# A change to a kernel

A Trainium2 kernel in Tile. Each change is traced through the code before it is run; then its result is given, and at the end why.

## The inputs

From the reference program:

~~~python
kernel_name = 'mk_cond_seq_d1_seqx_r2_a43de0'
~~~

The reference program's inputs, by name, type and shape:

~~~text
x: float32 [16, 512, 512]
cond_1024: float32 [16, 512]
mask_BxSxSx11_ik0: int32 [16, 512, 512, 11]
L0_cond_W_self: float32 [512, 1024]
L0_cond_b_self: float32 [512]
L0_cond_w_bias: float32 [11]
L0_cond_b_bias: float32 []
L0_cond_Wq: float32 [2, 512, 512]
L0_cond_bq: float32 [2, 512]
L0_cond_Wk: float32 [2, 512, 512]
L0_cond_bk: float32 [2, 512]
L0_cond_Wout: float32 [2, 16, 32, 512]
L0_cond_bout: float32 [2, 512]
~~~

## The kernel

This version passes the check below. Parts that the changes do not touch are left out, as marked.

~~~python
from contextlib import ExitStack
import concourse.bass as bass
import concourse.tile as tile
from concourse import mybir
from concourse._compat import with_exitstack
F32 = mybir.dt.float32
I32 = mybir.dt.int32
AF = mybir.ActivationFunctionType
ALU = mybir.AluOpType
AX = mybir.AxisListType
P = 128
NEG = -9000000000000000.0
@with_exitstack
def gat_kernel(
    ctx: ExitStack,
    tc: tile.TileContext,
    xT,
    xn,
    xkvT,
    qT,
    adj,
    wsT,
# ... lines 23 to 33 left out
):
    nc = tc.nc
    B, F, N = xT.shape
    NG, L = adj.shape[4], adj.shape[5]
    H, DH = 16, 32
    C = F // P
    HL = P // DH
    NT = N // P
    BM = B * NG
    S = 2 * NG
    W = H * S
    ND = NG - 1
    WD = H * 2 * ND
    R = P // HL
    ORDERED = [(2 * j + k, 2 * a + l) for j, l in ((0, 0), (1, 0), (1, 1), (0, 1)) for k in range(2) for a in range(2)]
    HA = 2
    RA = P // HA
    HH = H // HA
    UW = WD // C
    FW = W // C
    NH = N // 2
    NE = NG // 2
    HN = NH - NE
    HF = F // 2
    MW = 16
    RW = NG - MW
    SCALE = float(1.0 / DH**0.5)
    PSUM = bass.MemoryType.PSUM
    DRAM = bass.MemoryType.DRAM
    const = ctx.enter_context(tc.tile_pool(name="const", bufs=1))
    dram = ctx.enter_context(tc.tile_pool(name="dram", bufs=1, space=DRAM))
    load = ctx.enter_context(tc.tile_pool(name="load", bufs=2))
    sfp = ctx.enter_context(tc.tile_pool(name="sfp", bufs=3))
    msk = ctx.enter_context(tc.tile_pool(name="msk", bufs=2))
    acc = {}
    own = ctx.enter_context(tc.tile_pool(name="ps_own", bufs=1, space=PSUM))
    ps_v, ps_u = (own.tile([P, 512], F32, name=f"ps_{n}") for n in "vu")
    def bank(name, at=0):
        if at % C > 1:
            return (ps_u, ps_v)[at % C - 2]
        return acc["pool"].tile([P, 512], F32, tag="acc", name=name)
    ctx.enter_context(tc.manual_schedule())
    ws_v = const.tile([P, C, F], F32, name="ws_v")
    ws_s = const.tile([P, 4, 2, F // 2], F32, name="ws_s")
    qw = const.tile([P, C, B], F32, name="qw")
    bo = const.tile([P, C], F32, name="bo")
    wb_sb = const.tile([P, L], F32, name="wb_sb")
    bb_sb = const.tile([P, 1], F32, name="bb_sb")
    kvn = const.tile([P, C, BM], F32, name="kvn")
    qd = const.tile([P, 2, B], F32, name="qd")
    g0 = const.tile([P, C * C, UW], F32, name="g0")
    zero = const.tile([P, P], F32, name="zero")
    cq_d = dram.tile([B, H, 2, NG], F32, name="cq_d")
    vw_d = dram.tile([2, C, BM, P], F32, name="vw_d")
    bd_d = dram.tile([C, B, 32, 2, P], F32, name="bd_d")
    g_d = dram.tile([C * C, P, B - 2, WD // C], F32, name="g_d")
    g1_d = dram.tile([C * C, P, WD // C], F32, name="g1_d")
    nz_d = dram.tile([B, N], F32, name="nz_d")
    xs, xns, rss, adjs, nzs, sfs, cqs, vds = {}, {}, {}, {}, {}, {}, {}, {}
    wts, outs, held, sf_ps, conds, prods, both = {}, {}, [None] * 3, {}, {}, {}, {}
    sums, us, soft_w, diffs = {}, {}, {}, {}
    gs = {0: g0}
    def load_x(b, ks):
        if b not in xs:
            own = {"tag": "x", "bufs": 3} if b % C < C - 1 else {"tag": "x3", "bufs": 1}
            xs[b] = (load if b % C < C - 1 else xsum).tile([P, C, N], F32, name=f"x{b}", **own)
        at = slice(ks[0], ks[-1] + 1)
        nc.sync.dma_start(xs[b][:, at], xT[b].rearrange("(c p) n -> p c n", p=P)[:, at])
    def load_xn(b, h):
        t = xns[b, h] = load.tile([P, 2, F], F32, tag="xn", name=f"xn{b}_{h}")
        nc.sync.dma_start(t, xn[b].rearrange("(p j) f -> p j f", j=4)[:, 2 * h : 2 * h + 2])
    def load_adj(b, h):
        if b not in adjs:
            adjs[b] = load.tile([P, C, S * L], I32, tag="adj", name=f"adj{b}", bufs=1)
        at = bass.ts(h, 2)
        nc.sync.dma_start(adjs[b][:, at], adj[b, :, at].rearrange("p t d m l -> p t (d m l)"))
    def load_cq(b):
        cqs[b] = load.tile([P, HA, FW], F32, tag="cq", name=f"cq{b}", bufs=1)
        for a in range(HA):
            nc.sync.dma_start(
                cqs[b][bass.ts(a, RA)].rearrange("p h m -> p (h m)"),
                cq_d[b : b + 1, bass.ts(a, HH)].rearrange("b h d m -> b (h d m)").partition_broadcast(RA),
            )
    def load_keys(b, n):
        src = g1_d if b == 1 else g_d[:, :, b - 2]
        at = bass.ts(n, C)
        nc.sync.dma_start(gs[b % 2][:, at], src.rearrange("x p w -> p x w")[:, at])
    def load_values(b):
        vds[b] = work.tile([P, HA, 2, P], F32, tag="vd", name=f"vd{b}")
        for q in range(HL):
            nc.sync.dma_start(
                vds[b][bass.ts(q, 32)].rearrange("p c i w -> p c (i w)"),
                bd_d[bass.ts(q // HA, HA), b].rearrange("c r i w -> r c (i w)"),
            )
    def clear_blocks(_):
        nc.sync.dma_start(
            bd_d[:, :, :, 1].rearrange("c b r w -> (c b r) w").rearrange("(n p) w -> p n w", p=P),
            zero.unsqueeze(1).to_broadcast([P, C * B * 32 // P, P]),
        )
    def value_blocks():
        return bd_d.rearrange("c b r i w -> (c b) r i w"), vw_d.rearrange("d c (b m) w -> d (c b) m w", m=NG)
    def blocks(_):
        bb, vv = value_blocks()
        for d in range(2):
            nc.sync.dma_start(bb[:, bass.ts(d, MW), 0], vv[d, :, :MW])
    def shared_blocks(_):
        bb, vv = value_blocks()
        for e in range(HL):
            for d in range(2):
                at, w = e * 2 * RW + d * RW, bass.ts(e, DH)
                nc.sync.dma_start(bb[:, at : at + RW, 1, w], vv[d, :, MW:, w])
    def row_sum(b, j):
        if b not in rss:
            rss[b] = msk.tile([P, 4], F32, tag="rs", name=f"rs{b}")
        t = xns[b, j // 2]
        nc.scalar.activation(t[:, j % 2], t[:, j % 2], AF.Identity, accum_out=rss[b][:, j : j + 1])
    def row_flag(b):
        t = held[0] = msk.tile([P, 4], F32, tag="nz4", name=f"nz4_{b}")
        nc.gpsimd.tensor_scalar(t, rss[b], 0.0, 0.0, ALU.is_equal, ALU.is_equal)
    def store_nz(b):
        nc.sync.dma_start(nz_d[b].rearrange("(p j) -> p j", j=4), held[0])
    def load_nz(b):
        nzs[b] = load.tile([P, N], F32, tag="nz", name=f"nz{b}")
        nc.sync.dma_start(nzs[b], nz_d[b : b + 1].partition_broadcast(P))
    def row_sums(b):
        t = rss[b] = load.tile([P, 2, F], F32, tag="xn", name=f"rx{b}")[:, 0]
        nc.gpsimd.tensor_add(t, xs[b][:, 0], xs[b][:, 1])
        for k in range(2, C):
            nc.gpsimd.tensor_add(t, t, xs[b][:, k])
    def row_flags(b):
        ps = bank(f"ps_nz{b}", 3)
        nc.tensor.matmul(ps[:, :N], ones, rss[b], start=True, stop=True)
        nzs[b] = load.tile([P, N], F32, tag="nz", name=f"nz{b}")
        nc.vector.tensor_scalar(nzs[b], ps[:, :N], 0.0, None, ALU.not_equal)
    def half(l):
        return slice(l * NH + NE, (l + 1) * NH)
    def self_feat(b, f, h, parts, to=None):
        for i, ks in parts:
            if (i, ks[0]) == (0, 0):
# ... lines 173 to 184 left out
    def self_copy(b, f, h):
        ps = sf_ps.pop((b, f, h))
        for i in range(2):
            nc.vector.scalar_tensor_tensor(
                sfs[b][:, 2 * f + i, half(h)], nzs[b][:, half(h)], qw[:, 2 * f + i, b : b + 1],
                ps[:, bass.ts(i, HN)], ALU.mult, ALU.add,
            )
    def weight_sums():
        (a11, a12), (a21, a22) = [[ws_v[:, 2 * j : 2 * j + 2, bass.ts(i, HF)] for j in range(2)] for i in range(2)]
        s1, s2, s3, s4 = (ws_s[:, i] for i in range(4))
        nc.gpsimd.tensor_add(s1, a21, a22)
        nc.gpsimd.tensor_sub(s2, s1, a11)
        nc.gpsimd.tensor_sub(s3, a11, a21)
        nc.gpsimd.tensor_sub(s4, a12, s2)
    def new_self(b):
        sfs[b] = sfp.tile([P, C, N], F32, tag="sf", name=f"sf{b}")
        nc.scalar.copy(
            sfs[b].rearrange("p c (l n) -> p c l n", l=2)[:, :, :, :NE],
            kvn[:, :, bass.ts(b, NG)].rearrange("p c (l n) -> p c l n", l=2),
        )
    def x_block(b, j, l):
        return xs[b][:, 2 * j : 2 * j + 2, half(l)]
    def x_sum(b, n):
        t = sums[b, n] = xsum.tile([P, 2, HN], F32, tag=f"t{n}", name=f"t{b}_{n}")
        one, two = {
            1: lambda: (x_block(b, 0, 1), x_block(b, 0, 0)),
            2: lambda: (x_block(b, 1, 1), sums[b, 1]),
            3: lambda: (x_block(b, 1, 1), x_block(b, 0, 1)),
            4: lambda: (x_block(b, 1, 0), sums[b, 2]),
        }[n]()
        nc.gpsimd.tensor_sub(t, one, two)
    def side(t):
        return t[:, : 2 * HN].rearrange("p (i n) -> p i n", i=2)
# ... lines 218 to 228 left out
        to = ps_v if n in (2, 3, 5) else ps_u
# ... lines 230 to 241 left out
    def feature_copy(b, n):
        t = us[b, n] = xsum.tile([P, 2, HN], F32, tag=f"f{n}", name=f"f{b}_{n}")
        nc.scalar.copy(t, side(ps_u))
    def feature_second(b):
        t = us[b, 2] = xsum.tile([P, 2, HN], F32, tag="f2", name=f"f{b}_2")
        for i in range(2):
            nc.vector.scalar_tensor_tensor(
                t[:, i], nzs[b][:, half(1)], qd[:, i, b : b + 1], ps_u[:, bass.ts(i, HN)], ALU.mult, ALU.add
            )
    def feature_third(b):
        for i in range(2):
            nc.vector.scalar_tensor_tensor(
                sfs[b][:, 2 + i, half(0)], nzs[b][:, half(0)], qw[:, 2 + i, b : b + 1],
                ps_u[:, bass.ts(i, HN)], ALU.mult, ALU.add,
            )
    def feature_seed(b, f):
        for i in range(2):
            nc.scalar.activation(
                ps_v[:, bass.ts(i, HN)], nzs[b][:, half(f)], AF.Copy, scale=qw[:, 2 * f + i, b : b + 1]
            )
    def feature_join(b, f, l, n):
        nc.vector.tensor_add(sfs[b][:, 2 * f : 2 * f + 2, half(l)], side(ps_v), us.pop((b, n)))
    def label_sums(b):
        if b not in prods:
            prods[b] = msk.tile([P, C * S, L + 1], F32, tag="prod", name=f"prod{b}", bufs=1)
        return prods[b]
    def labels(b, rows=slice(0, C * S)):
        return adjs[b].rearrange("p t (m l) -> p (t m) l", l=L)[:, rows]
    def first_mask_mul(h):
        rows = bass.ts(h, 2 * S)
        p = label_sums(0)[:, rows, :L]
        nc.scalar.copy(p, labels(0, rows))
        nc.gpsimd.tensor_mul(p, p, wb_sb.unsqueeze(1).to_broadcast([P, 2 * S, L]))
    def first_mask_count(h):
        rows = bass.ts(h, 2 * S)
        mask_count(0, rows)
        mask_bias(0, rows)
    def first_mask_sum(h):
        mask_sum(0, bass.ts(h, 2 * S))
    def mask_mul(b):
        for l in range(L):
            nc.scalar.activation(label_sums(b)[:, :, l], labels(b)[:, :, l], AF.Copy, scale=wb_sb[:, l : l + 1])
    def mask_count(b, rows=slice(0, C * S)):
        if b not in conds:
            conds[b] = msk.tile([P, C * S], F32, tag="cond", name=f"cond{b}", bufs=1)
        nc.vector.tensor_reduce(conds[b][:, rows], labels(b, rows), AX.X, ALU.add)
    def mask_bias(b, rows=slice(0, C * S)):
        nc.gpsimd.tensor_scalar(label_sums(b)[:, rows, L], conds[b][:, rows], 0.0, NEG, ALU.is_le, ALU.mult)
    def mask_sum(b, rows=slice(0, C * S)):
        if rows.start == 0:
            sums[b, "mask"] = msk.tile([P, C * S], F32, tag="add", name=f"add{b}", bufs=1)
        nc.vector.tensor_reduce(sums[b, "mask"][:, rows], prods[b][:, rows], AX.X, ALU.add)
    def mask_spread(b, units=(0, 1), halves=range(HA)):
        at = slice(units[0], units[-1] + 1)
        if b not in both:
            both[b] = msk.tile([P, 2, C, S], F32, tag="both", name=f"both{b}")
        for a in halves:
            for g in range(HA):
                to = both[b].rearrange("p i (y x) m -> p i y x m", x=HA)[bass.ts(a, RA), at, :, g]
                of = sums[b, "mask"].rearrange("p (i y m) -> p i y m", i=2, m=S)[bass.ts(g, RA), at]
                nc.scalar.copy(to, of)
    def grid(t):
        return t.rearrange("p b (x s) -> p (b x) s", s=NH)[:, :, :FW]
    def by_head(t):
        return t.rearrange("p j (e m) -> p j e m", m=S)
    def mask_of(b, i):
        return both[b][:, i].unsqueeze(2).to_broadcast([P, C, HL, S])
    def over_groups(t):
        return t.unsqueeze(1).to_broadcast([P, C, FW])
    def key_block(b, n):
        return gs[b % 2][:, bass.ts(n, C)].rearrange("p (k a) w -> p k a w", a=HA)
    def self_block(b, i, j):
        return sfs[b][:, 2 * j : 2 * j + 2, bass.ts(i, NH)]
    def key_sum(b, n):
        t = sums[b, "t", n] = xsum.tile([P, 2, HA, UW], F32, tag=f"k{n}", name=f"k{b}_{n}")
        op, one, two = {
            2: (nc.gpsimd.tensor_add, lambda: key_block(b, 3), lambda: key_block(b, 0)),
            1: (nc.gpsimd.tensor_sub, lambda: key_block(b, 2), lambda: sums[b, "t", 2]),
            4: (nc.gpsimd.tensor_sub, lambda: key_block(b, 1), lambda: sums[b, "t", 2]),
        }[n]
        op(t, one(), two())
    def self_sum(b, n):
        t = sums[b, "s", n] = xsum.tile([P, 2, NH], F32, tag=f"s{n}", name=f"s{b}_{n}")
        op, one, two = {
            1: (nc.gpsimd.tensor_add, lambda: self_block(b, 1, 0), lambda: self_block(b, 1, 1)),
            2: (nc.gpsimd.tensor_sub, lambda: sums[b, "s", 1], lambda: self_block(b, 0, 0)),
            3: (nc.gpsimd.tensor_sub, lambda: self_block(b, 0, 0), lambda: self_block(b, 1, 0)),
            4: (nc.gpsimd.tensor_sub, lambda: self_block(b, 0, 1), lambda: sums[b, "s", 2]),
        }[n]
        op(t, one(), two())
    def score_product(b, n):
        rows, keys, to = {
# ... lines 334 to 336 left out
            4: (lambda: self_block(b, 1, 1), lambda: sums[b, "t", 4], ps_a),
            5: (lambda: sums[b, "s", 1], lambda: sums[b, "t", 1], ps_e),
            6: (lambda: sums[b, "s", 2], lambda: sums[b, "t", 2], ps_a),
            7: (lambda: sums[b, "s", 3], lambda: key_block(b, 3), ps_a),
        }[n]
        rows, keys, to = rows(), keys(), grid(to).rearrange("p j (x m) -> p j x m", m=NG)
        for k in range(2):
            for j in range(C):
                for a in range(HA):
                    nc.tensor.matmul(
                        to[bass.ts(a, RA), j, :, 1:], rows[:, k, bass.ts(j, RA)],
                        keys[:, k, a].rearrange("p (x m) -> p x m", m=ND),
                        start=False, stop=k == 1, skip_group_check=True,
                    )
    def seed_scores(b):
        nc.scalar.copy(grid(ps_a), over_groups(cqs[b][:, 0]))
    def seed_masks(b):
        nc.scalar.copy(by_head(grid(ps_w)), mask_of(b, 0))
    def seed_rest(b):
        nc.scalar.copy(grid(ps_e), over_groups(diffs[b]))
    def bias_difference(b):
        t = diffs[b] = load.tile([P, FW], F32, tag="cqd", name=f"cqd{b}", bufs=1)
        nc.gpsimd.tensor_sub(t, cqs[b][:, 1], cqs[b][:, 0])
    def score_part(b, n):
        return xsum.tile([P, C, FW], F32, tag=f"u{n}", name=f"u{b}_{n}")
    def first_part(b):
        us[b, "1"] = score_part(b, 1)
        nc.scalar.copy(us[b, "1"], grid(ps_a))
    def masked_part(b, n):
        us[b, str(n)] = score_part(b, n)
        nc.vector.tensor_add(by_head(us[b, str(n)]), by_head(grid(ps_a)), mask_of(b, n - 2))
    def unit(b, i, l):
        t = soft_w[b, i, l] = soft.tile([P, C, FW], F32, tag=f"s{i}{l}", name=f"s{b}_{i}{l}", bufs=1)
        if (i, l) == (1, 0):
            nc.vector.tensor_add(by_head(t), by_head(grid(ps_a)), mask_of(b, 1))
        else:
            n, of = {(0, 0): ("1", ps_w), (0, 1): ("2", ps_e), (1, 1): ("3", ps_e)}[i, l]
            nc.vector.tensor_add(t, grid(of), us.pop((b, n)))
    def rows_of(b, i, l):
        return soft_w[b, i, l].rearrange("p j (x m) -> p (j x) m", m=NG)
    def maximum(i, l):
        bank, at = {(0, 0): (ps_w, 0), (1, 0): (ps_a, 0), (1, 1): (ps_a, 1), (0, 1): (ps_e, 0)}[i, l]
        return bank[:, 0, bass.ds(FW + at * 32, 32)]
    def unit_max(b, i, l):
        nc.vector.tensor_reduce(maximum(i, l), rows_of(b, i, l), AX.X, ALU.max)
    def unit_sub(b, i, l):
        t = rows_of(b, i, l)
        nc.vector.tensor_sub(t, t, maximum(i, l).unsqueeze(2).to_broadcast([P, 32, NG]))
    def unit_exp(b, i, l):
        t = soft_w[b, i, l].rearrange("p j w -> p (j w)")
        nc.scalar.activation(t, t, AF.Exp)
    def unit_sum(b, i, l):
        sm = us[b, "sum", i, l] = soft.tile([P, 32], F32, tag=f"sm{i}{l}", name=f"sm{b}_{i}{l}", bufs=1)
        nc.vector.tensor_reduce(sm, rows_of(b, i, l), AX.X, ALU.add)
        nc.vector.reciprocal(sm, sm)
    def unit_normal(b, i, l):
        t = rows_of(b, i, l)
        nc.gpsimd.tensor_mul(t, t, us.pop((b, "sum", i, l)).unsqueeze(2).to_broadcast([P, 32, NG]))
    def unit_turn(b, i, l):
        if b not in wts:
            wts[b] = work.tile([P, 2, HA, W], F32, tag="wt", name=f"wt{b}", bufs=2)
        t = rows_of(b, i, l)
        nc.vector.transpose(wts[b][:, i, l, : W * 4 // 5], t[:, :, :MW])
        nc.vector.transpose(wts[b][:, i, l, W * 4 // 5 :], t[:, :, MW:])
    def turned(t):
        return t.rearrange("p (x g n) -> p g x n", g=HA, n=32)
    def out_banks(a, c):
        return (ps_w, ps_e)[a][:, :, bass.ts(c, NH)].rearrange("p g (x n) -> p g x n", n=32)
    def seed_out(b, a):
        for c in range(HA):
            n = a * HA + c
            nc.scalar.activation(out_banks(a, c), turned(sfs[b][:, n]), AF.Identity, bias=bo[:, n : n + 1])
    def attend(b):
        heads = wts[b][:, :, :, : W * 4 // 5].rearrange("p i l (j e n) -> p i l j e n", j=C, n=32)
        ends = wts[b][:, :, :, W * 4 // 5 :].rearrange("p i l (j n) -> p i l j n", n=32)
        def mm(q, c, to, lhs, rhs):
            a, g = q // HA, q % HA
            nc.tensor.matmul(
                (ps_w, ps_e)[a][to, g, bass.ts(c, NH)].rearrange("p (i j n) -> p i j n", i=2, n=32), lhs, rhs,
                start=False, stop=True, skip_group_check=True,
            )
        for c in range(HA):
            for q in range(HL):
                r = bass.ts(q, 32)
                mm(q, c, slice(0, P), vds[b][r, c, 1], ends[r, :, c])
        for c in range(HA):
            for e in range(HL):
# ... lines 424 to 426 left out
    def relu(b, a):
        outs[b, a] = work.tile([P, HA, N], F32, tag=f"o{a}", name=f"o{b}_{a}")
        for c in range(HA):
            nc.scalar.activation(turned(outs[b, a][:, c]), out_banks(a, c), AF.Relu)
    def residual(b, c):
        t = outs[b, c // HA][:, c % HA]
        nc.gpsimd.tensor_add(t, t, xs[b][:, c])
    def store(b, c):
        nc.sync.dma_start(out[b, bass.ts(c, P)], outs[b, c // HA][:, c % HA])
    with tc.tile_pool(name="setup", bufs=1) as sp, tc.tile_pool(
        name="ps_acc", bufs=2, space=PSUM
    ) as acc["pool"], tc.tile_pool(name="ps_s", bufs=2, space=PSUM) as ps_s:
        wo_sb = sp.tile([P, 2, C, F], F32, name="wo_sb")
        kvT = sp.tile([P, C, BM], F32, name="kvT")
        wq_sb = sp.tile([P, 2, C, F], F32, name="wq_sb")
        khD = sp.tile([P, 2 * C, B * ND], F32, name="khD")
        q_sb = sp.tile([P, C, B], F32, name="q_sb")
        sel = sp.tile([P, B], F32, name="sel")
        bs_sb = sp.tile([P, C], F32, name="bs_sb")
        bk_sb = sp.tile([P, 2, C], F32, name="bk_sb")
        bq_sb = sp.tile([P, 2, C], F32, name="bq_sb")
        bo_sb = sp.tile([P, 2, C], F32, name="bo_sb")
        bqw = sp.tile([P, 2, C], F32, name="bqw")
        bqbd = sp.tile([P, 2, C, DH], F32, name="bqbd")
        ones = sp.tile([P, P], F32, name="ones")
        br_sb = sp.tile([P, F], F32, name="br_sb")
        ws_q = load.tile([P, C, F], F32, tag="x", name="ws_q", bufs=3)
        wk_sb = [sfp.tile([P, C, F], F32, tag="sf", name=f"wk{d}") for d in range(2)]
        with tc.tile_pool(name="setup_k", bufs=1) as sk:
            xkv = sk.tile([P, C, BM], F32, name="xkv")
            nzk = sk.tile([P, BM], F32, name="nzk")
            rsk = sk.tile([P, BM], F32, name="rsk")
            nc.vector.memset(ones, 1.0)
            ps_q = ps_s.tile([P, 2, 512], F32, tag="s", name="ps_q4")
# ... lines 461 to 464 left out
            for k in range(C):
# ... lines 466 to 468 left out
                )
            warm = bank("ps_warm")
            for _ in range(7):
                nc.tensor.matmul(warm[:, :P], ones, ones, start=True, stop=True)
            def rows(sb, src, queue=nc.sync):
                queue.dma_start(sb, src.rearrange("(c p) f -> p c f", p=P))
            def kv_rows(k, queue=nc.sync):
                rows(xkv[:, k : k + 1], xkvT[bass.ts(k, P)])
                rows(ws_v[:, k : k + 1], wsT[bass.ts(k, P)], queue)
            kv_rows(0, nc.scalar)
            kv_rows(1, nc.scalar)
            nc.scalar.dma_start(bs_sb, b_self)
            nc.scalar.dma_start(bk_sb, bk)
            nc.sync.dma_start(q_sb, qT)
            rows(ws_q, wsT[F:])
            kv_rows(2)
# ... lines 485 to 487 left out
            for d in range(2):
                rows(wq_sb[:, d], wq[d])
            nc.sync.dma_start(br_sb, b_row.partition_broadcast(P))
            load_x(0, range(C))
            nc.sync.dma_start(wb_sb, w_bias.partition_broadcast(P))
            load_adj(0, 0)
            nc.sync.dma_start(bq_sb, bq)
            nc.sync.dma_start(bb_sb, b_bias.partition_broadcast(P))
            nc.sync.dma_start(bo_sb, bout)
            for d in range(2):
                rows(wo_sb[:, d], woT[d])
# ... lines 499 to 501 left out
            for k in range(2, C):
                nc.gpsimd.tensor_add(rsk, rsk, xkv[:, k])
            kv_ps = [bank(f"ps_kv{fc}", fc) for fc in range(C)]
            def kv_terms(fc, k):
                for a in range(HL):
                    nc.tensor.matmul(
                        kv_ps[fc][bass.ts(a, R), :BM], ws_v[:, k, bass.ds(fc * P + a * R, R)], xkv[:, k],
                        start=(k == 0), stop=(k == C - 1),
                    )
# ... lines 511 to 513 left out
            for k in range(C):
                nc.tensor.matmul(
                    ps_q[bass.ds(k * DH, B), 0], q_sb[:, k], ws_q[:, k], start=True, stop=True
                )
            q4 = sk.tile([P, F], F32, name="q4")
# ... lines 519 to 521 left out
            nc.tensor.matmul(ps_q[:, 1, :BM], ones, rsk, start=True, stop=True)
            nc.vector.tensor_scalar(nzk, ps_q[:, 1, :BM], 0.0, None, ALU.not_equal)
            ps = ps_s.tile([P, 2, 512], F32, tag="s", name="ps_q")
            for c in range(C):
# ... lines 526 to 536 left out
            for fc in range(C):
                qp = sk.tile([P, B, NG], F32, tag="qp", name=f"qp{fc}", bufs=4)
                engine = nc.gpsimd if fc else nc.vector
                engine.tensor_mul(
                    qp, nzk.rearrange("p (b m) -> p b m", m=NG),
# ... lines 542 to 548 left out
            def key_rows(d, jc):
                ps = bank(f"ps_k{d}{jc}", d + 2 * (0, 2, 1, 3).index(jc))
                for k in range(C):
                    for a in range(HL):
                        nc.tensor.matmul(
                            ps[bass.ts(a, R), :BM], wk_sb[d][:, k, bass.ds(jc * P + a * R, R)], kvT[:, k],
                            start=(k == 0), stop=(k == C - 1),
                        )
                p3 = ps[:, :BM].rearrange("p (b m) -> p b m", m=NG)
                kh0 = msk.tile([P, B], F32, tag="kh0", name=f"kh0{d}{jc}", bufs=4)
                nc.scalar.activation(kh0, p3[:, :, 0], AF.Identity, bias=bk_sb[:, d, jc : jc + 1])
                nc.vector.scalar_tensor_tensor(
                    khD[:, d * C + jc].rearrange("p (b m) -> p b m", m=ND), p3[:, :, 1:],
                    bk_sb[:, d, jc : jc + 1], kh0.unsqueeze(2).to_broadcast([P, B, ND]),
                    ALU.add, ALU.subtract,
                )
            def bias_terms(d, c):
                t = sp.tile([P, F], F32, tag="full", name=f"bqt{d}{c}", bufs=2)
                nc.vector.scalar_tensor_tensor(
                    t, wq_sb[:, d, c], 1.0, br_sb, ALU.mult, ALU.mult, accum_out=bqw[:, d, c : c + 1],
                )
            def biases():
                nc.vector.tensor_add(bqw, bqw, bq_sb)
                for hl in range(HL):
                    nc.vector.tensor_scalar(
                        bqbd[bass.ts(hl, DH), :, :, hl], bqw[bass.ts(hl, DH)], SCALE, None, ALU.mult
                    )
                nc.vector.tensor_add(bo, bo_sb[:, 0], bo_sb[:, 1])
                nc.vector.tensor_add(bo, bo, bs_sb)
        with tc.tile_pool(name="setup_g", bufs=4) as sg:
            def bias_scores(d):
                ps = bank(f"ps_c{d}", 2 + d)
                for c in range(C):
                    nc.tensor.matmul(
# ... lines 583 to 585 left out
                if d == 0:
                    stages["c"] = load.tile([P, 2, F], F32, tag="xn", name="c")
# ... lines 588 to 599 left out
            def values(t, ds, k):
                rows = min(P, BM - t * P)
                if k == 0:
                    held[1 + t // 2] = bank(f"ps_v{t}{ds[0]}")
                ps = held[1 + t // 2]
                for i, d in enumerate(ds):
                    for a in range(rows // R):
                        nc.tensor.matmul(
                            ps[bass.ds(i * rows + a * R, R)], kvT[:, k, bass.ds(t * P + a * R, R)], wo_sb[:, d, k],
                            start=(k == 0), stop=(k == C - 1),
                        )
                if k == C - 1:
                    v = sp.tile([P, F], F32, tag="full", name=f"v{t}{ds[0]}", bufs=2)
                    nc.vector.tensor_copy(v, ps)
                    for i, d in enumerate(ds):
                        nc.gpsimd.dma_start(
                            vw_d[d, :, bass.ds(t * P, rows)].rearrange("c r w -> r c w"),
                            v[bass.ds(i * rows, rows)].rearrange("p (c w) -> p c w", c=C),
                        )
            stages = {}
            HB = B // 2
            def weight_differences(hg):
                low, high = (wq_sb[:, :, hg, bass.ts(j, HF)] for j in range(2))
                nc.gpsimd.tensor_sub(low, high, low)
            def keys(runs):
                pairs = [ps_s.tile([P, 2, 512], F32, tag="s", name=f"ps_g{runs[0]}{i}") for i in range(2)]
                at = 0
                for at_g, d, lo, hi in runs:
                    fc, hg = ORDERED[at_g]
                    n = (hi - lo) * HB * ND
                    for hl in range(HL):
                        r = bass.ts(hl, DH)
                        nc.tensor.matmul(
                            pairs[hl // 2][:, hl % 2, at : at + n], wq_sb[r, d, hg, bass.ts(fc, P)],
                            khD[r, d * C + hg, lo * HB * ND : hi * HB * ND], start=True, stop=True,
                        )
                    at += n
                at = 0
                for at_g, d, lo, hi in runs:
                    n = (hi - lo) * HB * ND
                    if at_g not in stages:
                        stages[at_g] = sg.tile([P, B, HL, 2, ND], F32, tag="st", name=f"st{at_g}")
                    st = stages[at_g]
                    for half in range(2):
                        to = st[:, lo * HB : hi * HB, bass.ts(half, 2), d].rearrange("p b h m -> p h b m")
                        of = pairs[half][:, :, at : at + n].rearrange("p h (b m) -> p h b m", m=ND)
                        if half == 0:
                            nc.scalar.activation(to, of, AF.Copy, scale=SCALE)
                        else:
                            nc.vector.tensor_scalar(to, of, SCALE, None, ALU.mult)
                    at += n
                    if d == 1 and hi == 2:
                        to, of = g0[:, at_g], st[:, 0].rearrange("p h d m -> p (h d m)")
                        if at_g < 3 * C:
                            nc.sync.dma_start(to, of)
                        else:
                            nc.gpsimd.tensor_copy(to, of)
                        nc.sync.dma_start(g1_d[at_g], st[:, 1].rearrange("p h d m -> p (h d m)"))
                        nc.sync.dma_start(g_d[at_g], st[:, 2:])
            def self_step(b, f, h, i, k):
                self_feat(b, f, h, ((i, (k,)),), ps_v if (f, h) == (0, 1) else ps_u)
                if (i, k) == (1, C - 1):
                    self_copy(b, f, h)
# ... lines 663 to 676 left out
            for n in range(0, len(halves), 3):
                runs = []
                for at_g, d, i in halves[n : n + 3]:
                    if runs and runs[-1][:2] == (at_g, d):
                        runs[-1] = (at_g, d, runs[-1][2], i + 1)
                    else:
                        runs.append((at_g, d, i, i + 1))
                bursts.append(runs)
            rest = [(d, hg) for hg in (0, 2, 1, 3) for d in range(2)]
            first = None
            for n, runs in enumerate(bursts):
                for i in range(len(rest)):
                    if i < (4 if n == 0 else 1) or any((d, ORDERED[at_g][1]) == rest[0] for at_g, d, _, _ in runs):
                        key_rows(*rest.pop(0))
                keys(runs)
                if rest:
                    for d in range(2):
                        bias_terms(d, n)
                    continue
                first = n if first is None else first
                for kind in plan[n - first] if n - first < len(plan) else ():
                    f, args = steps[kind].pop(0)
                    f(*args)
# ... lines 700 to 722 left out
    ps_loop = ctx.enter_context(tc.tile_pool(name="ps_loop", bufs=1, space=PSUM))
    xsum = ctx.enter_context(tc.tile_pool(name="xsum", bufs=1))
    soft = ctx.enter_context(tc.tile_pool(name="soft", bufs=1))
    work = ctx.enter_context(tc.tile_pool(name="work", bufs=1))
    ps_a, ps_w, ps_e = (ps_loop.tile([P, 2, 512], F32, name=f"ps_{n}") for n in "awe")
    gs[1] = soft.tile([P, C * C, UW], F32, name="g1")
    units = ((0, 0), (1, 0), (1, 1), (0, 1))
    steps = {
# ... lines 731 to 742 left out
        "seedA": seed_scores, "seedD": seed_masks, "seedE": seed_rest, "cqd": bias_difference,
        "u1": first_part, "u2p": lambda b: masked_part(b, 2), "u3p": lambda b: masked_part(b, 3),
        "soW": lambda b: seed_out(b, 0), "soE": lambda b: seed_out(b, 1), "OUT": attend,
        "reluW": lambda b: relu(b, 0), "reluE": lambda b: relu(b, 1),
        "lab": mask_mul, "cnt": mask_count, "msc": mask_bias, "lsum": mask_sum, "spread": mask_spread,
    }
# ... lines 749 to 751 left out
    for n in range(1, 5):
        steps[f"xs{n}"] = lambda b, n=n: x_sum(b, n)
        steps[f"S{n}"] = lambda b, n=n: self_sum(b, n)
        steps[f"T{n}"] = lambda b, n=n: key_sum(b, n)
# ... lines 756 to 763 left out
    made = {
        0: "Lx1 Lx2 Lxn1 Lxn2 rs12 rs34 fl Snz Lnz xs1 xs2 xs3 xs4 f1 f2 f3 f4 f5 f6 f7 cu1 u2s cu3 cfin sd j11 sc "
        "j22 j12 nself Ladj1 Ladj2 lab cnt msc lsum spread Lcq Lk11 Lk21 Lk22 Lt3 T2 S1 S2 cqd T1 S3 T4",
        1: "Lx1 Lx2 Lxn1 Lxn2 rs12 rs34 fl Snz Lnz",
    }
    made = {(name, b) for b, names in made.items() for name in names.split()}
    order = """
        S3:0 sr21:1 P1:0 Lv:1 reluW:2 S2:0 tr11:1 Lcq:-1 reluE:2 sr12:1 f1:-1 nm21:1 Lt3:-1 u1:0 cnt:-1 seedE:0
        Lk21:-1 res3:2 seedD:0 P6:0 cu1:-1 Lk22:-1 nm12:1 lab:-1 tr21:1 St3:2 P2:0 xs1:-1 u2p:0 Lk11:-1 tr12:1
        cqd:-1 res1:2 P5:0 c11:0 xs2:-1 St1:2 mx11:0 sb11:0 res0:2 P7:0 ex11:0 xs4:-1 Ladj1:-2 sd:-1 f6:-1 u3p:0
        msc:-1 rs34:-2 St0:2 sr11:0 S4:0 P4:0 Ladj2:-2 nself:-1 c22:0 rs12:-2 xs3:-1 u2s:-1 nm11:0 soW:1 lsum:-1
        f2:-1 Lxn1:-3 fl:-2 res2:2 P3:0 Snz:-2 Lxn2:-3 c21:0 spread:-1 T2:-1 j11:-1 mx21:0 sc:-1 f7:-1 Lx2:-2
        T1:-1 c12:0 mx22:0 T4:-1 f5:-1 mx12:0 cu3:-1 St2:2 sb22:0 Lx1:-2 f4:-1 ex22:0 j22:-1 sb12:0 sr22:0 f3:-1
        soE:1 sb21:0 ex12:0 nm22:0 OUT:1 ex21:0 j12:-1 cfin:-1 seedA:-1 S1:-1 tr22:0 Lnz:-2
    """
    order = [(name, int(back)) for name, back in (step.split(":") for step in order.split())]
# ... lines 780 to 782 left out
    moved = [[(name, int(b)) for name, b in (step.split(":") for step in pair.split("/"))] for pair in moved.split()]
    last = B - 1
    ends = {}
    def plain_grid(i, js):
        if i == 0:
            return part(grid(ps_a), js)
        t = (ps_u, ps_v)[js[0] // 2].rearrange("p (x s) -> p x s", s=NH)[:, :, :FW]
        return t[:, js[0] % 2 : js[-1] % 2 + 1]
    def fourth_keys():
        t = ends["keys"] = xsum.tile([P, 2, HA, UW], F32, tag="k2", name="k_last")
        nc.gpsimd.tensor_sub(t, key_block(last, 2), key_block(last, 3))
    def full_bias(i, l, tag):
        t = ends["full", i, l] = xsum.tile([P, C, FW], F32, tag=tag, name=f"full{i}{l}")
        nc.gpsimd.tensor_add(by_head(t), by_head(over_groups(cqs[last][:, l])), mask_of(last, i))
    def seed_plain(i, l, js=range(C)):
        nc.scalar.copy(plain_grid(i, js), part(ends["full", i, l], js))
    def plain_scores(i, l, groups=range(C)):
        for j in groups:
            to = plain_grid(i, (j,)).rearrange("p j (x m) -> p j x m", m=NG)
            for f in range(2):
                rows = self_block(last, i, f)
                keys = ends["keys"] if (f, l) == (0, 1) else key_block(last, f if l == 0 else 2)
                for k in range(2):
                    for a in range(HA):
                        nc.tensor.matmul(
                            to[bass.ts(a, RA), 0, :, 1:], rows[:, k, bass.ts(j, RA)],
                            keys[:, k, a].rearrange("p (x m) -> p x m", m=ND),
                            start=False, stop=(f, k) == (1, 1), skip_group_check=True,
                        )
    def part(t, js):
        return t[:, js[0] : js[-1] + 1]
    def plain_max(i, l, js=range(C)):
        if (i, l) not in ends:
            ends[i, l] = soft.tile([P, C, FW], F32, tag=f"s{i}{l}", name=f"last{i}{l}", bufs=1)
            ends["max", i, l] = soft.tile([P, C, 2 * HL], F32, tag=f"sm{i}{l}", name=f"max{i}{l}", bufs=1)
        of = plain_grid(i, js).rearrange("p j (x m) -> p j x m", m=NG)
        mx = part(ends["max", i, l], js)
        nc.vector.tensor_reduce(mx, of, AX.X, ALU.max)
        to = part(ends[i, l], js).rearrange("p j (x m) -> p j x m", m=NG)
        nc.vector.tensor_sub(to, of, mx.unsqueeze(3).to_broadcast([P, len(js), 2 * HL, NG]))
    def plain_exp(i, l, js=range(C)):
        t = part(ends[i, l], js).rearrange("p j w -> p (j w)")
        nc.scalar.activation(t, t, AF.Exp)
    def plain_rows(i, l, js):
        return part(ends[i, l], js).rearrange("p j (x m) -> p (j x) m", m=NG)
    def plain_sum(i, l, js=range(C)):
        sm = part(ends["max", i, l], js).rearrange("p j x -> p (j x)")
        nc.vector.tensor_reduce(sm, plain_rows(i, l, js), AX.X, ALU.add)
        nc.vector.reciprocal(sm, sm)
    def plain_normal(i, l, js=range(C), engine=nc.gpsimd):
        t = plain_rows(i, l, js)
        sm = part(ends["max", i, l], js).rearrange("p j x -> p (j x)")
        engine.tensor_mul(t, t, sm.unsqueeze(2).to_broadcast([P, len(js) * 2 * HL, NG]))
    def plain_turn(i, l, js=range(C)):
        if last not in wts:
            wts[last] = work.tile([P, 2, HA, W], F32, tag="wt", name=f"wt{last}", bufs=2)
        t, to = plain_rows(i, l, js), wts[last][:, i, l]
        nc.vector.transpose(to[:, js[0] * P : (js[-1] + 1) * P], t[:, :, :MW])
        nc.vector.transpose(to[:, W * 4 // 5 :][:, js[0] * 32 : (js[-1] + 1) * 32], t[:, :, MW:])
    def end_banks(a, c):
        if c == 0:
            return [(ps_w, ps_e)[a][:, :, :NH].rearrange("p g (x n) -> p g x n", n=32)]
        if a == 0:
            return [ps_a[:, :, :NH].rearrange("p g (x n) -> p g x n", n=32)]
        return [t[:, :NH].rearrange("p (g x n) -> p g x n", g=1, n=32) for t in (ps_u, ps_v)]
    def end_parts(a, c, of):
        banks = end_banks(a, c)
        return zip(banks, [of] if len(banks) == 1 else [of[:, :1], of[:, 1:]])
    def end_sum(n):
        if "sum" not in ends:
            ends["sum"] = load.tile([P, C, N], F32, tag="x", name="end_sum", bufs=3)
        nc.gpsimd.tensor_add(ends["sum"][:, n], sfs[last][:, n], xs[last][:, n])
    def seed_end(a, c):
        n = a * HA + c
        for to, of in end_parts(a, c, turned(ends["sum"][:, n])):
            nc.scalar.activation(to, of, AF.Identity, bias=bo[:, n : n + 1])
    def attend_end(c, units):
        lo, n = units[0], len(units)
        heads = wts[last][:, lo : lo + n, c, : W * 4 // 5].rearrange("p i (j e n) -> p i j e n", j=C, n=32)
        rests = wts[last][:, lo : lo + n, c, W * 4 // 5 :].rearrange("p i (j n) -> p i j n", n=32)
        def mm(q, to, lhs, rhs):
            a, g = q // HA, q % HA
            bank = ((ps_u, ps_v)[g] if a else ps_a[:, g]) if c else (ps_w, ps_e)[a][:, g]
            nc.tensor.matmul(
                bank[to, bass.ds(lo * P, n * P)].rearrange("p (i j n) -> p i j n", i=n, n=32),
                lhs, rhs, start=False, stop=True, skip_group_check=True,
            )
        for q in range(HL):
            r = bass.ts(q, 32)
            mm(q, slice(0, P), vds[last][r, c, 1], rests[r])
        for e in range(HL):
            for q in range(HL):
                r = bass.ts(q, 32)
                mm(q, bass.ts(e, DH), vds[last][r, c, 0, bass.ts(e, DH)], heads[r, :, :, e])
    def end_max(a, c):
        if "out" not in ends:
            ends["out"] = load.tile([P, C, N], F32, tag="x", name="end_out", bufs=3)
        to, x = (turned(t[:, a * HA + c]) for t in (ends["out"], xs[last]))
        for (of, into), (_, of_x) in zip(end_parts(a, c, to), end_parts(a, c, x)):
            nc.vector.tensor_max(into, of, of_x)
    def end_store(a, c, queue=nc.sync):
        n = a * HA + c
        queue.dma_start(out[last, bass.ts(n, P)], ends["out"][:, n])
    instead = {
        "T2": fourth_keys, "T1": lambda: full_bias(0, 0, "u1"), "T4": lambda: full_bias(1, 0, "u2"), "S1": lambda: end_sum(0),
        "seedA": lambda: seed_plain(0, 0), "cqd": lambda: None,
    }
    with tc.manual_schedule():
        key_sum(0, 2)
        self_sum(0, 1)
        self_sum(0, 2)
        bias_difference(0)
        key_sum(0, 1)
        self_sum(0, 3)
        key_sum(0, 4)
        self_feat(0, 1, 0, ((0, range(C)),), ps_v)
        for n, t in enumerate(t[:, g] for t in (ps_a, ps_w, ps_e) for g in range(2)):
            r = bass.ts(n % HL, 32)
            nc.tensor.matmul(
                t.rearrange("p (x n) -> p x n", n=P), zero[r],
                zero[r].unsqueeze(1).to_broadcast([32, C, P]), start=True, stop=True,
            )
        self_feat(0, 1, 0, ((1, range(C)),), ps_v)
        self_copy(0, 1, 0)
        steady = [(name, period - back) for period in range(-3, last) for name, back in order]
        for step, ahead in moved:
            if step in steady:
                steady.remove(step)
            steady.insert(steady.index(ahead), step)
        for name, b in steady:
            if b == last and name in instead:
                instead[name]()
            elif 0 <= b < B and (name, b) not in made:
                steps[name](b)
        def go(names):
            for name in names.split():
                name, back = name.split(":")
                steps[name](last - int(back))
        first, second = (0, 1), (2, 3)
        go("reluW:2 sr21:1 Lv:1 tr11:1 reluE:2 sr12:1 nm21:1 res3:2")
        seed_plain(1, 0, first)
        seed_plain(1, 0, second)
        plain_scores(0, 0)
        plain_scores(1, 0)
        go("nm12:1 tr21:1 St3:2 tr12:1 res1:2 St1:2 soW:1 soE:1")
        full_bias(0, 1, "u3")
        go("res0:2 St0:2")
        plain_max(0, 0)
        plain_exp(0, 0)
        seed_plain(0, 1)
        plain_sum(0, 0)
        plain_normal(0, 0)
        full_bias(1, 1, "u1")
        go("res2:2 St2:2")
        plain_max(1, 0, first)
        plain_max(1, 0, second)
        plain_scores(0, 1)
        plain_exp(1, 0)
        seed_plain(1, 1, first)
        seed_plain(1, 1, second)
        plain_turn(0, 0)
        plain_sum(1, 0)
        plain_normal(1, 0)
        end_sum(2)
        end_sum(1)
        go("OUT:1 Lv:0")
        plain_max(0, 1)
        plain_exp(0, 1)
        plain_turn(1, 0)
        plain_sum(0, 1)
        plain_scores(1, 1, first)
        plain_scores(1, 1, second)
        go("reluW:1 reluE:1")
        plain_normal(0, 1)
        end_sum(3)
        go("res0:1 St0:1")
        for a in range(HA):
            seed_end(a, 0)
        plain_max(1, 1, first)
        plain_exp(1, 1, first)
        attend_end(0, (0, 1))
        seed_end(0, 1)
        plain_turn(0, 1)
        plain_max(1, 1, second)
        plain_exp(1, 1, second)
        seed_end(1, 1)
        plain_sum(1, 1, first)
        plain_normal(1, 1, first)
        plain_sum(1, 1, second)
        plain_turn(1, 1, first)
        plain_normal(1, 1, second, nc.vector)
        plain_turn(1, 1, second)
        go("res1:1 St1:1 res2:1 St2:1 res3:1 St3:1")
        attend_end(1, (0,))
        attend_end(1, (1,))
        for c in range(HA):
            for a in range(HA):
                end_max(a, c)
                end_store(a, c, nc.sync if (a, c) == (1, 1) else nc.scalar)
def kernel(**inputs):
    import numpy as np
    import concourse.bacc as bacc
    from concourse.bass_utils import run_bass_kernel_spmd
    given = {k: np.asarray(v) for k, v in inputs.items()}
    x = given["x"]
    mask = given["mask_BxSxSx11_ik0"]
    w = {k[len("L0_cond_"):]: v for k, v in given.items() if k.startswith("L0_cond_")}
    B, N, F = x.shape
    NG = 20
    NE, NH = NG // 2, N // 2
    order = np.r_[:NE, NG : NH + NE, NE:NG, NH + NE : N]
    def chunked(a):
        return np.moveaxis(a.reshape(*a.shape[:-1], F // P, P), -1, 0)
    host = {
        "xT": x[:, order].transpose(0, 2, 1),
        "xn": x[:, order],
        "xkvT": x[:, :NG].reshape(B * NG, F).T,
        "qT": chunked(given["cond_1024"]).transpose(0, 2, 1),
        "adj": np.stack([mask[:, :, :NG], mask[:, :NG].transpose(0, 2, 1, 3)], axis=2)[:, order]
        .reshape(B, 4, 2, 64, 2, NG, -1).transpose(0, 2, 3, 1, 4, 5, 6).reshape(B, 128, 4, 2, NG, -1),
        "wsT": w["W_self"].T,
        "b_self": chunked(w["b_self"]),
        "b_row": w["b_self"].reshape(1, -1),
        "w_bias": w["w_bias"].reshape(1, -1),
        "b_bias": w["b_bias"].reshape(1, 1),
        "wq": w["Wq"],
        "bq": chunked(w["bq"]),
        "wkT": w["Wk"].transpose(0, 2, 1),
        "bk": chunked(w["bk"]),
        "woT": w["Wout"].reshape(2, F, F).transpose(0, 2, 1),
        "bout": chunked(w["bout"]),
    }
    nc = bacc.Bacc("TRN2", target_bir_lowering=False, num_devices=1)
    arrays, args = {}, []
    for name, a in host.items():
        a = np.ascontiguousarray(a)
        arrays[f"in_{name}"] = a
        args.append(nc.dram_tensor(f"in_{name}", a.shape, mybir.dt.from_np(a.dtype), kind="ExternalInput").ap())
    args.append(nc.dram_tensor("out_T", (B, F, N), F32, kind="ExternalOutput").ap())
    with tile.TileContext(nc) as tc:
        gat_kernel(tc, *args)
    r = run_bass_kernel_spmd(nc, [arrays], core_ids=[0])
    back = np.argsort(order)
    return np.ascontiguousarray(np.asarray(r.results[0]["out_T"]).transpose(0, 2, 1)[:, back])
~~~

## The check

Each version is built for the chip and then run in the instruction-level simulator with its race detector on. The run must end, and the outputs must be finite and agree with the reference within bounds. A version can fail by a data race, a semaphore race, a deadlock, NaN or inf, wrong values, a read of memory that it has not written, or a refusal by the build. The simulator fills memory that was never written with NaN and refuses most reads of bytes that still belong to an earlier tile. Tile gives a tile its slot at its first write; tiles of one tag take their slots in the order in which the code first writes them, while other ready work may be reordered; a deadlock over slots is found when the kernel is built.

## Change 1, to the kernel above

~~~diff
--- before.py
+++ after.py
@@ -839,22 +839,22 @@
         t, to = plain_rows(i, l, js), wts[last][:, i, l]
         nc.vector.transpose(to[:, js[0] * P : (js[-1] + 1) * P], t[:, :, :MW])
         nc.vector.transpose(to[:, W * 4 // 5 :][:, js[0] * 32 : (js[-1] + 1) * 32], t[:, :, MW:])
-    def end_banks(a, c):
+    def end_banks(a, c, i):
         if c == 0:
             return [(ps_w, ps_e)[a][:, :, :NH].rearrange("p g (x n) -> p g x n", n=32)]
+        if i == 1:
+            return [(ps_w, ps_e)[a][:, :, :P].rearrange("p g (x n) -> p g x n", n=32)]
         if a == 0:
-            return [ps_a[:, :, :NH].rearrange("p g (x n) -> p g x n", n=32)]
-        return [t[:, :NH].rearrange("p (g x n) -> p g x n", g=1, n=32) for t in (ps_u, ps_v)]
-    def end_parts(a, c, of):
-        banks = end_banks(a, c)
+            return [ps_a[:, :, :P].rearrange("p g (x n) -> p g x n", n=32)]
+        return [t[:, :P].rearrange("p (g x n) -> p g x n", g=1, n=32) for t in (ps_u, ps_v)]
+    def end_parts(a, c, i, t):
+        of = turned(t[:, a * HA + c])
+        of = of if c == 0 else of[:, :, bass.ts(i, C)]
+        banks = end_banks(a, c, i)
         return zip(banks, [of] if len(banks) == 1 else [of[:, :1], of[:, 1:]])
-    def end_sum(n):
-        if "sum" not in ends:
-            ends["sum"] = load.tile([P, C, N], F32, tag="x", name="end_sum", bufs=3)
-        nc.gpsimd.tensor_add(ends["sum"][:, n], sfs[last][:, n], xs[last][:, n])
-    def seed_end(a, c):
+    def seed_end(a, c, i=0):
         n = a * HA + c
-        for to, of in end_parts(a, c, turned(ends["sum"][:, n])):
+        for to, of in end_parts(a, c, i, sfs[last]):
             nc.scalar.activation(to, of, AF.Identity, bias=bo[:, n : n + 1])
     def attend_end(c, units):
         lo, n = units[0], len(units)
@@ -862,9 +862,9 @@
         rests = wts[last][:, lo : lo + n, c, W * 4 // 5 :].rearrange("p i (j n) -> p i j n", n=32)
         def mm(q, to, lhs, rhs):
             a, g = q // HA, q % HA
-            bank = ((ps_u, ps_v)[g] if a else ps_a[:, g]) if c else (ps_w, ps_e)[a][:, g]
+            bank = ((ps_u, ps_v)[g] if a else ps_a[:, g]) if (c, lo) == (1, 0) else (ps_w, ps_e)[a][:, g]
             nc.tensor.matmul(
-                bank[to, bass.ds(lo * P, n * P)].rearrange("p (i j n) -> p i j n", i=n, n=32),
+                bank[to, : n * P].rearrange("p (i j n) -> p i j n", i=n, n=32),
                 lhs, rhs, start=False, stop=True, skip_group_check=True,
             )
         for q in range(HL):
@@ -874,17 +874,35 @@
             for q in range(HL):
                 r = bass.ts(q, 32)
                 mm(q, bass.ts(e, DH), vds[last][r, c, 0, bass.ts(e, DH)], heads[r, :, :, e])
-    def end_max(a, c):
+    def end_out():
         if "out" not in ends:
             ends["out"] = load.tile([P, C, N], F32, tag="x", name="end_out", bufs=3)
-        to, x = (turned(t[:, a * HA + c]) for t in (ends["out"], xs[last]))
-        for (of, into), (_, of_x) in zip(end_parts(a, c, to), end_parts(a, c, x)):
-            nc.vector.tensor_max(into, of, of_x)
-    def end_store(a, c, queue=nc.sync):
+        return ends["out"]
+    def rectified(to, of, x):
+        nc.vector.scalar_tensor_tensor(to, of, 0.0, x, ALU.max, ALU.add)
+    def end_both(a, c, i=0):
+        parts = [end_parts(a, c, i, t) for t in (end_out(), xs[last])]
+        for (of, to), (_, x) in zip(*parts):
+            rectified(to, of, x)
+    def end_relu(a):
+        for of, to in end_parts(a, 0, 0, end_out()):
+            nc.scalar.activation(to, of, AF.Relu)
+    def end_add(a):
+        t = end_out()[:, a * HA]
+        nc.gpsimd.tensor_add(t, t, xs[last][:, a * HA])
+    def end_store(a, c, at, queue):
         n = a * HA + c
-        queue.dma_start(out[last, bass.ts(n, P)], ends["out"][:, n])
+        queue.dma_start(out[last, bass.ts(n, P), at], end_out()[:, n, at])
+    def out_both(b, a, c):
+        if (b, a) not in outs:
+            outs[b, a] = work.tile([P, HA, N], F32, tag=f"o{a}", name=f"o{b}_{a}")
+        rectified(turned(outs[b, a][:, c]), out_banks(a, c), turned(xs[b][:, a * HA + c]))
+    def out_relu(b, a, c):
+        if (b, a) not in outs:
+            outs[b, a] = work.tile([P, HA, N], F32, tag=f"o{a}", name=f"o{b}_{a}")
+        nc.scalar.activation(turned(outs[b, a][:, c]), out_banks(a, c), AF.Relu)
     instead = {
-        "T2": fourth_keys, "T1": lambda: full_bias(0, 0, "u1"), "T4": lambda: full_bias(1, 0, "u2"), "S1": lambda: end_sum(0),
+        "T2": fourth_keys, "T1": lambda: full_bias(0, 0, "u1"), "T4": lambda: full_bias(1, 0, "u2"), "S1": lambda: None,
         "seedA": lambda: seed_plain(0, 0), "cqd": lambda: None,
     }
     with tc.manual_schedule():
@@ -943,8 +961,6 @@
         plain_turn(0, 0)
         plain_sum(1, 0)
         plain_normal(1, 0)
-        end_sum(2)
-        end_sum(1)
         go("OUT:1 Lv:0")
         plain_max(0, 1)
         plain_exp(0, 1)
@@ -952,33 +968,39 @@
         plain_sum(0, 1)
         plain_scores(1, 1, first)
         plain_scores(1, 1, second)
-        go("reluW:1 reluE:1")
+        out_both(last - 1, 0, 0)
+        for a, c in ((0, 1), (1, 0), (1, 1)):
+            out_relu(last - 1, a, c)
         plain_normal(0, 1)
-        end_sum(3)
-        go("res0:1 St0:1")
+        go("St0:1 res1:1 St1:1 res2:1 St2:1")
         for a in range(HA):
             seed_end(a, 0)
         plain_max(1, 1, first)
         plain_exp(1, 1, first)
+        seed_end(0, 1)
         attend_end(0, (0, 1))
-        seed_end(0, 1)
         plain_turn(0, 1)
+        plain_sum(1, 1, first)
+        plain_normal(1, 1, first)
         plain_max(1, 1, second)
         plain_exp(1, 1, second)
         seed_end(1, 1)
-        plain_sum(1, 1, first)
-        plain_normal(1, 1, first)
+        go("res3:1 St3:1")
+        plain_turn(1, 1, first)
         plain_sum(1, 1, second)
-        plain_turn(1, 1, first)
-        plain_normal(1, 1, second, nc.vector)
+        plain_normal(1, 1, second)
         plain_turn(1, 1, second)
-        go("res1:1 St1:1 res2:1 St2:1 res3:1 St3:1")
         attend_end(1, (0,))
+        for a in range(HA):
+            end_relu(a)
+            end_add(a)
+            end_store(a, 0, slice(0, N), nc.scalar)
+            seed_end(a, 1, 1)
         attend_end(1, (1,))
-        for c in range(HA):
+        for i in range(2):
             for a in range(HA):
-                end_max(a, c)
-                end_store(a, c, nc.sync if (a, c) == (1, 1) else nc.scalar)
+                end_both(a, 1, i)
+                end_store(a, 1, bass.ts(i, NH), nc.sync)
 def kernel(**inputs):
     import numpy as np
     import concourse.bacc as bacc
~~~

### Trace

1. The diff in order.
 - `end_banks`/`end_parts` take a unit index `i`. For c=1, i=0 uses `ps_a`, `ps_u`, `ps_v` columns 0:128, and i=1 uses `ps_w`/`ps_e` columns 0:128.
 - `end_sum` goes. `seed_end` reads `sfs[last]` directly.
 - `attend_end`'s `mm` picks the bank by `(c, lo)` and starts at column 0.
 - `end_max` goes. `rectified`, `end_both`, `end_relu` and `end_add` arrive, and `end_store` takes a column slice.
 - `out_both` and `out_relu` replace `relu` for b=last-1 (tags `o0`, `o1`).
 - `instead["S1"]` does nothing.
 - The tail is reordered, and the second `plain_normal` of (1,1) moves to GpSimd.

2. Sizes. The host reshape 4·2·64 gives N=512, so NH=256. F=512, C=4, HA=2, NG=20, FW=160. `turned` on [P,512] gives [P,2,8,32] with strides g=32, x=64, n=1. `of[:, :, bass.ts(i, C)]` takes x=4i..4i+3, which is columns 256i..256i+255. `end_store(a, 1, bass.ts(i, NH), nc.sync)` stores exactly those columns. The halves match.

3. Do seed, matmul and read name the same bank columns?
 - c=0, lo=0, n=2: the condition `(c, lo) == (1, 0)` is false, so the banks are `(ps_w, ps_e)[a][:, g]` with `: 256`. `end_banks` with c=0 gives `:NH`, shape [P,2,8,32].
 - c=1, lo=0, n=1: `ps_a[:, g]` or `ps_u`/`ps_v`, `:128`. The i=0 seed has the same columns, shape [P,2,4,32] or two of [P,1,4,32].
 - c=1, lo=1, n=1: `ps_w`/`ps_e`, `:128`, the same as i=1.
 The rearrange `i=n` splits 128 into 1·4·32 and 256 into 2·4·32, matching `rests` and `heads`.

4. Do matmuls with `start=False` add onto these seeds? The Trainium skill's PSUM page says ScalarE writes do not change the written bits, and a matmul adds only where the bit is set. The opening zero matmuls with `start=True` set all 512 columns of both banks of `ps_a`, `ps_w` and `ps_e` across all four quadrants (`zero[r]` is 128 columns wide). The printed score and attention matmuls there use `start=False`. For `ps_u` and `ps_v`, columns 0:128 lie inside the 0:256 that the earlier tail accumulated onto. The feature products that set them are partly left out, but the new range is a subset. It adds no column whose bit was not already needed.

5. Is a bank seeded while its old content is still wanted?
 - `seed_end(0, 1)` now comes before `attend_end(0, ...)`. The last reader of `ps_a` scores is `plain_max(0, 1)`, which is earlier, and `plain_scores(1, 1, ...)` goes to `ps_u`/`ps_v`. That is free.
 - `seed_end(1, 1)` follows both `plain_max(1, 1, first)` (`ps_u`) and `second` (`ps_v`).
 - `seed_end(a, 0)` follows `out_both` and the three `out_relu` calls, which together read both halves of `ps_w` and `ps_e`.
 - `seed_end(a, 1, 1)` overwrites `:128` after `end_relu(a)` has read `:256`. Both run on ScalarE, on tracked tiles.
 Bank conflicts between engines are tracked per tensor, so they are serialised.

6. Is the arithmetic still right? The old result was max(sf+x+bias+att, x). The new one is max(sf+bias+att, 0)+x, which is equal. `end_relu` and then `end_add` do the same for c=0: n is `a * HA`, and `xs[last][:, a * HA]` matches. No end sum remains in the seed, so x is added once.

7. Batch last-1. `out_both(last - 1, 0, 0)` covers chunk 0 with its residual, so `res0:1` must be absent, and it is. `out_relu` covers chunks 1, 2 and 3, and `res1`, `res2`, `res3` and all four stores follow. `outs[b, a]` is created once per a, by the `not in outs` test. The `o0` and `o1` slots were freed by `St0:2`..`St3:2`, all issued earlier.

8. Slots of tag `x`. `end_out` is first written by `end_relu(0)`. Its bufs is 3, and there is now one late tile instead of two. The host reshapes and `values` fit B=16, so xs[15] is in `x3` and xs[12..14] are in `x`. The new tile takes the oldest slot, xs[12]'s, whose residuals precede this tail. `sfs[last]` is held longer, but no later `sf` tile waits. No slot cycle appears.

9. Queue cycles? ScalarE: `end_relu(0)` waits on `attend_end(0)`, then a store waits on GpSimd's `end_add`, then seeds. TensorE: `attend_end(1, (1,))` waits on those seeds. GpSimd's `end_add` waits on `end_relu` only. `plain_turn(1, 1, second)` on VectorE waits on GpSimd's `plain_normal`, which is issued before it. Every wait points backwards in program order.

10. Are the added operands legal? `scalar_tensor_tensor(to, of, 0.0, x, ALU.max, ALU.add)` runs on VectorE with one PSUM input, one SBUF input and an SBUF output, all fp32, all from partition 0. The page limits VectorE to one PSUM tensor input, which holds. An immediate scalar already appears in `bias_terms`. The open question is rank: `turned(...)` has three free dimensions that do not merge (strides 32, 64, 1), while every printed `scalar_tensor_tensor` has at most two. The removed `tensor_max` took such views, but it is another instruction. The skill's Vector state page calls the plain two-tensor layout three 3-D patterns with no immediates. It does not say what layout the scalar form has. This stays a build risk without a deciding line.

11. Names and shapes. `end_parts` is a zip of (bank, part). `zip(*parts)` gives ((bank, to), (bank, x)), unpacked as `(of, to), (_, x)`. For a=1, c=1, i=0 the split `of[:, :1]`, `of[:, 1:]` pairs with `ps_u` and `ps_v`. No call to `end_sum` or `end_max` is left, and `S1` for the last batch had only fed the removed tile.

12. Stores. Chunks 0 and 2 are stored whole after `end_add`. Chunks 1 and 3 are stored by halves after each `end_both`, and the halves are disjoint. All of `out[last]` is written once.

13. Weighing. Addresses, seeds, slots, waits and arithmetic agree. The riskiest new access is i=1 reusing `ps_w`/`ps_e` columns 0:128. It is closed by `end_relu(a)` preceding `seed_end(a, 1, 1)` and by the opening zero matmuls. The remaining doubt is a build refusal of the three-dimensional `scalar_tensor_tensor`, which no printed rule establishes. The forecast is a pass.

Verdict before the run: it passes the check (chance of passing: 72 in 100).

### Result

The version was refused by the build.

~~~text
AssertionError: scalar_tensor_tensor: in1 lowers to [[2048, 128], [32, 2], [64, 8], [1, 32]], which has 3 free dimensions of more than one element; the compiler back end takes at most two besides the partition dimension (contiguous dimensions merge: slice or rearrange the operand so that they do, or issue one scalar_tensor_tensor per outer index) (the compiler back end: "ScalarTensorTensor instruction requires 2D or 3D inputs")
  line 1045, in kernel: gat_kernel(tc, *args)
  line 971, in gat_kernel: out_both(last - 1, 0, 0)
  line 899, in out_both: rectified(turned(outs[b, a][:, c]), out_banks(a, c), turned(xs[b][:, a * HA + c]))
  line 882, in rectified: nc.vector.scalar_tensor_tensor(to, of, 0.0, x, ALU.max, ALU.add)
~~~

## Trying a fix

Step 10 named this rank risk. The message's steps 32, 64 and 1, with counts 2, 8 and 32, are `turned(xs[b][:, a * HA + c])` in `out_both`. One instruction per outer index inside `rectified` leaves two free dimensions and also covers the calls from `end_both`.

~~~diff
--- before.py
+++ after.py
@@ -880,5 +880,6 @@
         return ends["out"]
     def rectified(to, of, x):
-        nc.vector.scalar_tensor_tensor(to, of, 0.0, x, ALU.max, ALU.add)
+        for g in range(to.shape[1]):
+            nc.vector.scalar_tensor_tensor(to[:, g], of[:, g], 0.0, x[:, g], ALU.max, ALU.add)
     def end_both(a, c, i=0):
         parts = [end_parts(a, c, i, t) for t in (end_out(), xs[last])]
~~~

Each operand now lowers to at most [64, 8] and [1, 32] after the partition, and the PSUM side merges further. The loop runs twice, or once for the `ps_u` and `ps_v` parts, and covers the same elements. No tile or slot is added. A later refusal or hazard in the reordered tail could have been hidden, but slots, seeds and waits recount cleanly, so a pass is likely. Chance of passing: 86 in 100.

The patched version passed the check.

The pass confirms that one `scalar_tensor_tensor` per outer index, at most two free dimensions each, gets through the build, and that the reordered tail holds in the simulator; the patched version was not run on a chip. The patch cures the fault for the check at its one source, `rectified`. It gives up the single instruction for both outer indices and keeps everything else that the change set out to do.

## Why change 1 failed

The message supplies the rule: at most two free dimensions that do not merge, beside the partition. In these operands an outer dimension merges when its step equals the inner step times the inner count. The `turned` views fail that; the PSUM operand passes, since `out_banks(a, c)` has contiguous x and n.

Before the change, `relu` put these views through `activation`, `residual` added flat rows with `tensor_add`, and `end_max` used `tensor_max`.

On a chip. The build refuses this version, so no program exists and nothing reaches a chip.

On a chip. The build refuses this version, so no program exists and nothing reaches a chip.

The trace in hindsight. Step 10 went wrong in its closing, not in its facts. It called the three free dimensions "a build risk without a deciding line", and step 13 forecast a pass. It had itself noted that `tensor_max`, which took such views, is another instruction, so that precedent did not support the forecast. The limit itself comes from the message. The loops `for i in range(2)` in `self_copy` and `feature_second` do not show it, because their scalar column changes with `i` in any case, and the two free dimensions in `key_rows` are an example and not a limit.

Step 10 also did not go through `end_both`. Three of its four calls have three free dimensions that do not merge; `end_both(1, 1, 0)`, split into two parts with one outer index each, would fit. The loop in the patched version serves them all.

Step 8 said that the host reshapes and `values` fit B=16. The reshapes leave B as a variable, and the printed `values` does not fix it either. That number was not derived.

To carry over. For any `scalar_tensor_tensor`, above all one that takes a `turned` or otherwise permuted view, merge each operand's dimensions by step and count. If more than two free dimensions of more than one element are left after that, the build refuses it, whatever other instructions took the same view.
